# A change to a kernel

A Trainium2 kernel in raw Bass. Each change is traced through the code before it is run; then its result is given, and at the end why.

## The inputs

The reference program's inputs, by name, type and shape:

~~~text
x: float32 [16, 256, 128]
ctx_1024: float32 [16, 1601, 128]
fside_BxSxS2_0: float32 [16, 256, 1601]
mask_BxSxS2_ik1: int32 [16, 256, 1601]
L0_attn_W_qkv: float32 [384, 128]
L0_attn_b_qkv: float32 [384]
L0_attn_W_out: float32 [128, 128]
L0_attn_b_out: float32 [128]
L0_attn_weight_q: float32 [16, 3, 8]
L0_attn_weight_v: float32 [16, 3, 8]
L0_xattn_wq_k: float32 [128, 128]
L0_xattn_wq_b: float32 [128]
L0_xattn_wk_k: float32 [128, 128]
L0_xattn_wk_b: float32 [128]
L0_xattn_wv_k: float32 [128, 128]
L0_xattn_wv_b: float32 [128]
L0_xattn_wo_k: float32 [128, 128]
L0_xattn_wo_b: float32 [128]
L0_ffn_router_W: float32 [128, 15]
L0_ffn_router_b: float32 [15]
L0_ffn_sW1: float32 [128, 128]
L0_ffn_sb1: float32 [128]
L0_ffn_sW2: float32 [128, 128]
L0_ffn_sb2: float32 [128]
L0_ffn_eW1: float32 [15, 128, 128]
L0_ffn_eb1: float32 [15, 128]
L0_ffn_eW2: float32 [15, 128, 128]
L0_ffn_eb2: float32 [15, 128]
~~~

## The kernel

This version passes the check below. Parts that the changes do not touch are left out, as marked.

~~~python
from contextlib import ExitStack
import concourse.bass as bass
from concourse import mybir
F32 = mybir.dt.float32
BF16 = mybir.dt.bfloat16
I32 = mybir.dt.int32
ALU = mybir.AluOpType
ACT = mybir.ActivationFunctionType
AX_X = mybir.AxisListType.X
P = 128
EPS = 1e-5
TT = 4
# ... lines 13 to 21 left out
    def sb(self, name, shape, dt=F32):
        return self.stack.enter_context(self.nc.sbuf_tensor(f"{self.name}_{name}", shape, dt))
    def ps(self, name, shape, dt=F32):
        return self.stack.enter_context(self.nc.psum_tensor(f"{self.name}_{name}", shape, dt))
    def sem(self, name):
        return self.stack.enter_context(self.nc.semaphore(f"{self.name}_{name}"))
def pass_wait(eng, passed):
    eng.sem_inc(passed, 1)
def row_bcast(vec, n=P):
    return vec.rearrange("(a m) -> a m", a=1).to_broadcast([n, vec.shape[0]])
def column(vec):
    return vec.rearrange("(m a) -> m a", a=1)
def make_identity(pool, ident, zeroed, made):
    pool.memset(ident[:, :], 0.0).then_inc(zeroed, 1)
    pool.wait_ge(zeroed, 1)
    pool.affine_select(out=ident[:, :], in_=ident[:, :], compare_op=ALU.not_equal, fill=1.0,
                       base=0, pattern=[[-1, P]], channel_multiplier=1).then_inc(made, 1)
def wavelet_pass(nc, x, W_qkv, b_qkv, W_out, b_out, weight_q, weight_v, x1_dram):
    B, L, D = x.shape
    H, M, Dh = weight_q.shape
    chunks = B * L // CH
# ... lines 43 to 45 left out
    with Scope(nc, "wav") as s:
        ident = s.sb("ident", [P, P])
# ... lines 48 to 78 left out
        x1 = [s.sb(f"x1{u}", [P, TT, P]) for u in range(2)]
# ... lines 80 to 85 left out
        zeroed, ident_made, eps_set = s.sem("zeroed"), s.sem("ident_made"), s.sem("eps_set")
# ... lines 87 to 102 left out
        for k, w in enumerate((weight_q, weight_v)):
            loads.append((wqv_rows[:, k, :].rearrange("m (h d) -> m h d", h=H), w.rearrange("h m d -> m h d")))
# ... lines 105 to 114 left out
        def _(pool):
            make_identity(pool, ident, zeroed, ident_made)
            pool.memset(eps[:, :], EPS).then_inc(eps_set, 1)
            pool.memset(ones[:, :], 1.0).then_inc(eps_set, 1)
            pool.sem_inc(x1_free, 2)
            with pool.Fori(0, chunks // 2) as i:
                for u in range(2):
                    c = i * 2 + u
                    pool.wait_ge(x1_ready, c + 1)
                    pool.dma_start(x1_t[bass.ds(c, 1)].rearrange("c p t d -> (c p) t d"), x1[u][:, :, :]).then_inc(stored[u], 16)
                    pool.wait_ge(stored[u], i * 16 + 16)
                    pool.sem_inc(x1_free, 1)
        @block.tensor
        def _(pe):
            def turn(c, u):
# ... lines 130 to 132 left out
                for t in range(TT):
                    last = pe.transpose(ps_x[:, t * P:(t + 1) * P], xin[u][:, t, :], ident[:, :])
# ... lines 135 to 138 left out
            for k in range(3):
                pe.transpose(ps_w[:, k * P:(k + 1) * P], w_nat[:, k, :], ident[:, :])
            for k in range(2):
                last = pe.transpose(ps_w[:, 3 * P + k * M:3 * P + (k + 1) * M], wqv_rows[:, k, :], ident[0:M, 0:M])
# ... lines 143 to 151 left out
            def finish(c, u):
                pe.wait_ge(mixed_ready, c + 1)
                for t in range(TT):
# ... lines 155 to 157 left out
                    last = pe.matmul(ps_o[u][:, tile], xT[u][:, tile], ident[:, :], start=False, stop=True)
# ... lines 159 to 171 left out
        def _(act):
            def front(c, u):
# ... lines 174 to 176 left out
                act.activation(xT[u][:, :], ps_x[:, :], ACT.Copy).then_inc(xT_copied, 1)
                act.wait_ge(xT_copied, c + 1)
                act.sem_inc(x_free, 1)
# ... lines 180 to 188 left out
            act.sem_inc(x_free, 2)
# ... lines 190 to 201 left out
        def _(dve):
# ... lines 203 to 207 left out
            dve.tensor_tensor(w_c[:, :], wqv_c[:, 0:M], wqv_c[:, M:2 * M], ALU.mult).then_inc(step, 1)
            dve.wait_ge(step, 1)
            dve.tensor_scalar(coef[:, 0:2], w_c[:, 0:2], S ** 9, None, ALU.mult).then_inc(step, 1)
            dve.tensor_scalar(coef[:, 2:3], w_c[:, 2:3], S ** 6, None, ALU.mult).then_inc(step, 1)
            STEPS = 16
            def wavelet(c, u):
# ... lines 214 to 218 left out
                dve.tensor_tensor(d1[:, :, :], q[:, :, 0::2], q[:, :, 1::2], ALU.subtract).then_inc(step, 1)
                dve.wait_ge(step, at + 1)
                dve.tensor_tensor(a2[:, :, :], a1[:, :, 0::2], a1[:, :, 1::2], ALU.add).then_inc(step, 1)
                dve.tensor_tensor(d2[:, :, :], a1[:, :, 0::2], a1[:, :, 1::2], ALU.subtract).then_inc(step, 1)
                dve.wait_ge(step, at + 3)
                dve.tensor_tensor(a3[:, :, :], a2[:, :, 0::2], a2[:, :, 1::2], ALU.add).then_inc(step, 1)
                dve.tensor_tensor(d3[:, :, :], a2[:, :, 0::2], a2[:, :, 1::2], ALU.subtract).then_inc(step, 1)
                dve.scalar_tensor_tensor(out=p3[:, :], in0=d1[:, 0, :], scalar=S ** 3, in1=d1[:, 1, :],
                                         op0=ALU.mult, op1=ALU.mult).then_inc(step, 1)
                dve.wait_ge(step, at + 4)
                dve.scalar_tensor_tensor(out=p2[:, :], in0=d2[:, 0, :], scalar=coef[:, 2:3], in1=d2[:, 1, :],
                                         op0=ALU.mult, op1=ALU.mult).then_inc(step, 1)
                dve.wait_ge(step, at + 6)
                dve.scalar_tensor_tensor(out=p1[:, :], in0=d3[:, 0, :], scalar=coef[:, 1:2], in1=d3[:, 1, :],
                                         op0=ALU.mult, op1=ALU.mult).then_inc(step, 1)
                dve.scalar_tensor_tensor(out=p0[:, :], in0=a3[:, 0, :], scalar=coef[:, 0:1], in1=a3[:, 1, :],
                                         op0=ALU.mult, op1=ALU.mult).then_inc(step, 1)
                dve.wait_ge(step, at + 10)
                dve.tensor_tensor(r1[:, 0::2], p0[:, :], p1[:, :], ALU.add).then_inc(step, 1)
                dve.tensor_tensor(r1[:, 1::2], p0[:, :], p1[:, :], ALU.subtract).then_inc(step, 1)
                dve.wait_ge(step, at + 12)
                dve.tensor_tensor(r2[:, 0::2], r1[:, :], p2[:, :], ALU.add).then_inc(step, 1)
                dve.tensor_tensor(r2[:, 1::2], r1[:, :], p2[:, :], ALU.subtract).then_inc(step, 1)
                dve.wait_ge(step, at + 14)
                dve.tensor_tensor(mixed[u][:, 0::2], r2[:, :], p3[:, :], ALU.add).then_inc(step, 1)
                dve.tensor_tensor(mixed[u][:, 1::2], r2[:, :], p3[:, :], ALU.subtract).then_inc(step, 1)
                dve.wait_ge(step, at + 16)
                dve.sem_inc(mixed_ready, 1)
            def normalize(c, u):
                dve.wait_ge(o_ready, c + 1)
                for t in range(TT):
                    last = dve.bn_stats(stats[:, t, :], ps_o[u][:, t * P:(t + 1) * P])
                last.then_inc(stats_ready, 1)
                dve.wait_ge(stats_ready, c + 1)
                pass_wait(dve, passed)
                for t in range(TT):
                    last = dve.bn_aggr(mv[:, t, :], stats[:, t, :])
                last.then_inc(var_ready, 1)
                dve.wait_ge(std_ready, c + 1)
                dve.reciprocal(rstd[:, :], std[:, :]).then_inc(rstd_ready, 1)
                dve.wait_ge(rstd_ready, c + 1)
                dve.wait_ge(x1_free, c + 1)
                for t in range(TT):
                    last = dve.tensor_scalar(x1[u][:, t, :], ps_o[u][:, t * P:(t + 1) * P], mv[:, t, 0:1], rstd[:, t:t + 1],
                                             ALU.subtract, ALU.mult)
                last.then_inc(x1_ready, 1)
            wavelet(0, 0)
            with dve.Fori(0, PAIRS) as i:
                for u in range(2):
                    wavelet(i * 2 + (u + 1), 1 - u)
                    normalize(i * 2 + u, u)
            wavelet(chunks - 1, 1)
            normalize(chunks - 2, 0)
            normalize(chunks - 1, 1)
class CrossShapes:
    G, HG, DH, LAG, RING = 4, 4, 8, 3, 4
    MASKED = 72
    TOP = 96
    DVE_TILES = (6, 8, 10, 12)
    FILLS = ((0, 9), (0, 10), (0, 12), (1, 1))
    SWEEPS = ((0, 1), (2, 3), (4, 5), (6, 7), (8, 9), (10, 11), (12,), (13, 14), (15,), (), (), (), ())
def cross_jobs(first, last):
    jobs = {(g, t): [] for g in range(4) for t in range(13)}
    jobs[0, 2].append("f5")
# ... lines 283 to 291 stand in the diff
        for k, slot in enumerate([(0, 11), (0, 12), (1, 0), (1, 1)]):
            jobs[slot].append(f"k{k}")
        for k, slot in enumerate([(1, 12), (2, 4), (2, 12), (3, 3)]):
            jobs[slot].append(f"v{k}")
        jobs[1, 2].append("x1")
        jobs[1, 3].append("q")
        jobs[1, 4].append("count")
        jobs[1, 8].append("total")
        jobs[1, 10].append("row")
        for k in range(5):
            jobs[3, (5, 7, 8, 11, 12)[k]].append(f"f{k}")
    for g in range(4):
        if not (last and g == 3):
            jobs[g, 9].insert(0, "top")
    return jobs
PREPARE = (["ctx0", "ctx1", "ctx2", "ctx3", "x1"] + [f"k{k}" for k in range(4)]
           + ["q", "count", "total", "row"] + [f"v{k}" for k in range(4)] + [f"f{k}" for k in range(5)] + ["top"])
def cross_pass(nc, ctx, gate, mask, wq, bq, wk, bk, wv, bv, wo, bo, x1_dram, y2_dram):
    C = CrossShapes
    B, SK, D = ctx.shape
    SQ = gate.shape[1]
    QT = SQ // P
# ... lines 314 to 317 left out
    G, HG, DH, LAG, RING, MASKED, TOP = C.G, C.HG, C.DH, C.LAG, C.RING, C.MASKED, C.TOP
    H = G * HG
    UNITS = HG * QT * 2
    NEG = -998244352.0
    TWO_ONES = 1.0019378662109375
    SCALE = DH ** -0.5
    VW = H * (DH + 1) + 24
    SLOTS = G * KT
    N_DVE = len(C.DVE_TILES)
    N_POOL = KT - N_DVE
    with Scope(nc, "x") as s:
        ident = s.sb("ident", [P, P])
# ... lines 330 to 336 stand in the diff
        wo_sb = s.sb("wo_sb", [P, G, P])
        b_rows = s.sb("b_rows", [1, 2, P])
        b_perm = s.sb("b_perm", [1, 2, P])
        b_qk = s.sb("b_qk", [P, 2])
        bv_sb = s.sb("bv_sb", [P, P])
        bo_sb = s.sb("bo_sb", [P, P])
        nat = s.sb("nat", [P, QT, SK])
# ... lines 344 to 348 left out
        q_f = s.sb("q_f", [P, SQ])
        q_part = [s.sb(f"q_part{n}", [P, SQ], BF16) for n in range(3)]
        k_aug = s.sb("k_aug", [P, H, PK], BF16)
        q_aug = [s.sb(f"q_aug{u}", [P, H, SQ], BF16) for u in range(2)]
        neg = [s.sb(f"neg{u}", [P, QT, PK], BF16) for u in range(2)]
        gate_T = s.sb("gate_T", [P, KT, SQ])
        values = [s.sb(f"values{u}", [P, KT, VW]) for u in range(2)]
        x1_nat = [s.sb(f"x1_nat{u}", [P, QT, D]) for u in range(2)]
        x1_T = s.sb("x1_T", [P, SQ])
        weights = [s.sb(f"weights{r}", [P, HG, 2 * SQ]) for r in range(RING)]
        swept = [s.sb(f"swept{u}", [P, HALF[0]], BF16) for u in range(2)]
        top2 = s.sb("top2", [P, HG * QT, 2])
        top = s.sb("top", [P, HG * QT])
        top_r = s.sb("top_r", [HG * QT, P])
        top_part = [s.sb(f"top_part{n}", [HG * QT, P], BF16) for n in range(3)]
        seen = s.sb("seen", [P, 2, KT])
        seen_n = s.sb("seen_n", [P, 2])
        whole = s.sb("whole", [P, 2])
        fast = s.sb("fast", [P, 1])
        row_c = s.sb("row_c", [P, 2 * HG, KT])
# ... lines 369 to 376 stand in the diff
        ps_m = [s.ps(f"ps_m{u}", [P, 1024]) for u in range(2)]
        ps_o = s.ps("ps_o", [P, 2 * SQ])
        ps_misc = s.ps("ps_misc", [P, 512])
        w_loaded, zeroed, made, set_dve = s.sem("w_loaded"), s.sem("zeroed"), s.sem("made"), s.sem("set_dve")
        b_turned, b_ready = s.sem("b_turned"), s.sem("b_ready")
# ... lines 382 to 387 left out
        misc_ready, misc_read = s.sem("misc_ready"), s.sem("misc_read")
        s_ready = s.sem("s_ready")
        exp_ready = s.sem("exp_ready")
        gated_dve, gated_pool = s.sem("gated_dve"), s.sem("gated_pool")
        applied = s.sem("applied")
        o_copied = s.sem("o_copied")
# ... lines 394 to 400 stand in the diff
        neg_made, general_made = s.sem("neg_made"), s.sem("general_made")
        seen_ready, fast_ready, row_ready = s.sem("seen_ready"), s.sem("fast_ready"), s.sem("row_ready")
        y2_ready = s.sem("y2_ready")
        passed = s.sem("passed")
        N_SET = 10
        block = s.stack.enter_context(nc.Block())
        x1_t = x1_dram.rearrange("(b t p) d -> b p t d", t=QT, p=P)
        y2_t = y2_dram.rearrange("(b t p) d -> b p t d", t=QT, p=P)
        gate_t = gate.rearrange("b (t p) k -> b p t k", t=QT)
        mask_t = mask.rearrange("b (t p) k -> b p t k", t=QT)
# ... lines 411 to 415 left out
        def job_numbers(jobs, b, is_first):
            base = len(PREPARE) if is_first else (b - 1) * n_inner + (len(PREPARE) + n_first)
            number, k = {}, 0
            for slot, names in jobs.items():
                for place in range(len(names)):
                    number[slot, place] = base + k
                    k += 1
            return number, base + k
        def cycles(eng, prologue, cycle, epilogue):
            prologue()
            cycle(0, 0, first_jobs, True, False)
            with eng.Fori(0, (B - 2) // 2) as i:
                for v in range(2):
                    cycle(i * 2 + (1 + v), (1 + v) % 2, inner_jobs, False, False)
            cycle(B - 1, (B - 1) % 2, last_jobs, False, True)
            epilogue()
        def walk(jobs, b, is_first):
            number, _ = job_numbers(jobs, b, is_first)
            for g in range(G):
                for t in range(KT):
                    yield g, t, b * SLOTS + (g * KT + t), [(number[(g, t), k], j) for k, j in enumerate(jobs[g, t])]
        END_JOB = len(PREPARE) + n_first + (B - 2) * n_inner + sum(len(v) for v in last_jobs.values())
        @block.sync
        def _(sp):
# ... lines 440 to 444 left out
            sp.wait_ge(made, 6)
            for j in range(HG):
                sp.dma_start(wo_sb[32 * j:32 * j + DH, :, :],
                             wo.rearrange("(g j d) n -> j d g n", g=G, j=HG)[j]).then_inc(w_loaded, 16)
            def place_k_part(g, n):
                for c in (3 * n, 3 * n + 1, 3 * n + 2):
                    sp.dma_start(k_aug[DH * c:DH * c + DH, HG * g:HG * g + HG, :], k_part[n][32 * g:32 * g + 32, :])\
                      .then_inc(k_loaded[g], 16)
            def place_row(g):
                sp.dma_start(k_aug[MASKED:MASKED + 1, HG * g:HG * g + HG, :], row_bf[:, :]).then_inc(k_loaded[g], 16)
            def place_q_part(u, n):
                for c in (n, n + 3, n + 6):
                    sp.dma_start(q_aug[u][DH * c:DH * c + DH, :, :], q_part[n][:, :]).then_inc(q_loaded[u], 16)
            def place_k(b, g):
                if not (isinstance(b, int) and b == 0):
                    sp.wait_ge(s_ready, (b - 1) * (2 * SLOTS) + 2 * KT * (g + 1))
                    pass_wait(sp, passed)
                sp.wait_ge(part_made[2], b + 1)
                for n in range(3):
                    place_k_part(g, n)
                place_row(g)
# ... lines 466 to 469 left out
            def place_top(b, g, u):
                sp.wait_ge(top_split, b * G + (g + 1))
                for n in range(3):
                    sp.dma_start(q_aug[u][TOP + n:TOP + n + 1, HG * g:HG * g + HG, :], top_part[n][:, :])\
                      .then_inc(top_loaded[g % 2], 16)
            def prologue():
                sp.wait_ge(made, 8)
# ... lines 477 to 482 left out
                place_k(0, 1)
                place_k(0, 2)
                place_top(0, 0, 0)
            def cycle(b, u, jobs, is_first, is_last):
                place_k(b, 3)
                place_top(b, 1, u)
                place_top(b, 2, u)
# ... lines 490 to 511 stand in the diff
            pool.tensor_copy(ident_bf[:, :], ident[:, :]).then_inc(made, 1)
            pool.memset(wo_sb[:, :, :], 0.0).then_inc(made, 1)
            pool.wait_ge(made, 6)
            pool.memset(k_aug[64:TOP, :, :].bitcast(F32), 0.0).then_inc(made, 1)
            pool.wait_ge(made, 7)
            pool.memset(k_aug[TOP:P, :, :].bitcast(F32), TWO_ONES).then_inc(made, 1)
            def remainder(b, n):
                pool.wait_ge(part_made[n], b + 1)
                pool.tensor_tensor(q_f[:, :], q_f[:, :], q_part[n][:, :], ALU.subtract)
                pool.tensor_tensor(k_f, k_f, k_part[n][:, :], ALU.subtract).then_inc(rest_made[n], 1)
            def prologue():
                pool.wait_ge(made, 8)
                remainder(0, 0)
                remainder(0, 1)
            def cycle(b, u, jobs, is_first, is_last):
                for g, t, n, _ in walk(jobs, b, is_first):
                    if t not in C.DVE_TILES:
                        pool.wait_ge(exp_ready, n * 2 + 4)
                        w = weights[(g * KT + t) % RING]
                        pool.tensor_tensor(w[:, :, 0:SQ], w[:, :, SQ:],
                                           gate_T[:, t, :].unsqueeze(1).to_broadcast([P, HG, SQ]), ALU.mult)\
# ... lines 533 to 539 left out
        def _(act):
# ... lines 541 to 544 left out
            def load_ctx(b):
                c = ctx[b] if isinstance(b, int) else ctx[bass.ds(b, 1)].rearrange("b k d -> (b k) d")
                act.dma_start(ctx_nat[:, 0:KT - 1, :], c[0:(KT - 1) * P, :].rearrange("(t p) d -> p t d", p=P))\
                   .then_inc(ctx_loaded, 16)
                act.dma_start(ctx_nat[0:REST, KT - 1, :], c[(KT - 1) * P:SK, :]).then_inc(ctx_loaded, 16)
# ... lines 550 to 556 stand in the diff
                if name[0] == "f" and k < 6:
                    act.activation(gate_T[:, 2 * k:2 * k + 2, :].rearrange("p t q -> p (t q)"), ps_misc[:, :],
                                   ACT.Copy).then_inc(misc_read, 1)
                elif name == "f6":
                    act.activation(gate_T[0:REST, KT - 1, :], ps_misc[0:REST, 0:SQ], ACT.Copy).then_inc(misc_read, 1)
# ... lines 562 to 569 stand in the diff
                    n = PK // 4
                    act.activation(k_f[:, n * k:n * k + n], ps_misc[:, 0:n], ACT.Identity, bias=b_qk[:, 1:2])\
                       .then_inc(misc_read, 1)
                elif name == "q":
                    act.activation(q_f[:, :], ps_misc[:, 0:SQ], ACT.Identity, bias=b_qk[:, 0:1], scale=SCALE)\
                       .then_inc(misc_read, 1)
                elif name == "row":
                    act.activation(row_bf[:, :], ps_misc[0:HG * KT, 0:P], ACT.Copy).then_inc(misc_read, 1)
            def part(b, n, half, copied=0, u=0):
                lo, hi = half * PK // 2, (half + 1) * PK // 2
                if half:
                    act.activation(k_part[n][:, lo:hi], k_f[:, lo:hi], ACT.Copy).then_inc(part_made[n], 1)
# ... lines 582 to 584 left out
                else:
                    act.wait_ge(misc_read, copied)
# ... lines 587 to 590 left out
                act.activation(q_part[n][:, :], q_f[:, :], ACT.Copy)
                act.activation(k_part[n][:, lo:hi], k_f[:, lo:hi], ACT.Copy)
            def fill(b, u, piece):
                t, lo, hi = piece // 2, piece % 2 * HALF[0], SK if piece % 2 else HALF[0]
                act.wait_ge(mask_loaded, b * 16 + 16)
                act.activation(neg[u][:, t, lo:hi], nat_int[:, t, lo:hi], ACT.Copy, scale=-NEG, bias=NEG).then_inc(neg_made, 1)
            def next_gate(b):
                act.wait_ge(neg_made, b * (2 * QT) + 2 * QT)
                load_gate(b)
            def copy_sums(c, n):
                act.wait_ge(applied, n + (1 - LAG + RING))
                act.wait_ge(o_normed, c)
                act.activation(o_sb[:, :], ps_o[:, :], ACT.Copy).then_inc(o_copied, 1)
# ... lines 604 to 606 left out
            def prologue():
                act.sem_inc(exp_ready, 2)
                act.sem_inc(o_copied, 1)
# ... lines 610 to 612 left out
                for J, name in enumerate(PREPARE):
                    if name == "k0":
                        act.wait_ge(b_ready, 2)
                    if mine(name):
                        copy_job(J, name)
                    if name == "q":
                        part(0, 0, 0, J + 1)
                        part(0, 0, 1)
                        for piece in range(2 * QT):
                            fill(0, 0, piece)
# ... lines 623 to 625 left out
                    if name == "row":
                        for half in range(2):
                            part(0, 2, half)
            def cycle(b, u, jobs, is_first, is_last):
                for g, t, n, todo in walk(jobs, b, is_first):
# ... lines 631 to 637 left out
                    for pair in range(2):
                        act.wait_ge(s_ready, n * 2 + (pair + 1))
                        act.activation(w[:, 2 * pair:2 * pair + 2, SQ:], ps_s[pair][:, :].rearrange("p (h q) -> p h q", h=2),
                                       ACT.Exp).then_inc(exp_ready, 1)
                    for J, name in todo:
# ... lines 643 to 650 left out
                        if mine(name):
                            copy_job(J, name)
# ... lines 653 to 663 left out
                    if (g, t) in C.FILLS:
                        fill(b + 1, 1 - u, C.FILLS.index((g, t)))
                    if (g, t) == (1, 2):
                        next_gate(b + 1)
                    if (g, t) == (1, 4):
                        part(b + 1, 0, 1)
                    if (g, t) in ((1, 6), (1, 7)):
                        part(b + 1, 1, t - 6)
                    if (g, t) in ((1, 10), (1, 11)):
# ... lines 673 to 679 stand in the diff
        @block.vector
        def _(dve):
            def unit(b, g, u, k):
                h, qt, half = k // (2 * QT), k // 2 % QT, k % 2
                m = b * (G * UNITS) + (g * UNITS + k)
                lo, n = half * HALF[0], HALF[half]
                if k == 0:
                    dve.wait_ge(neg_made, b * (2 * QT) + 2 * QT)
                dve.wait_ge(m_ready, m + 1)
                pass_wait(dve, passed)
                dve.tensor_tensor_reduce(out=swept[k % 2][:, 0:n], in0=ps_m[k % 2][:, 0:n], in1=neg[u][:, qt, lo:lo + n],
                                         scale=1.0, scalar=-3.0e38, op0=ALU.add, op1=ALU.max,
                                         accum_out=top2[:, h * QT + qt, half:half + 1]).then_inc(m_read, 1)
            def join(b, g):
                dve.wait_ge(m_read, b * (G * UNITS) + ((g + 1) * UNITS + 2))
                dve.tensor_tensor(top[:, :], top2[:, :, 0], top2[:, :, 1], ALU.max).then_inc(top_ready, 1)
            def split(J, b, g):
                x = ps_misc[0:HG * QT, 0:P]
                c = b * G + g
# ... lines 699 to 710 stand in the diff
                dve.tensor_scalar(seen[:, 1, :], ps_misc[:, 0:KT], SQ * NEG, None, ALU.is_le).then_inc(misc_read, 1)
                dve.wait_ge(misc_read, J + 1)
                dve.tensor_reduce(seen_n[:, :], seen[:, :, :], AX_X, ALU.add).then_inc(seen_ready, 1)
            def total(J, b, u):
                dve.wait_ge(misc_ready, J + 1)
                dve.tensor_reduce(whole[:, 0:1], ps_misc[:, 0:2], AX_X, ALU.add)
                dve.tensor_scalar(whole[:, 1:2], ps_misc[:, 0:1], 1.0, None, ALU.is_ge).then_inc(misc_read, 1)
                dve.wait_ge(misc_read, J + 1)
                dve.scalar_tensor_tensor(out=fast[:, :], in0=whole[:, 0:1], scalar=float(PK), in1=whole[:, 1:2],
                                         op0=ALU.is_ge, op1=ALU.mult).then_inc(fast_ready, 1)
                dve.wait_ge(fast_ready, b + 1)
                dve.tensor_scalar(row_c[:, :, :], seen[:, 1, :].unsqueeze(1).to_broadcast([P, 2 * HG, KT]), fast[:, 0:1], NEG, ALU.mult, ALU.mult).then_inc(row_ready, 1)
                dve.tensor_scalar(general[u][:, :], fast[:, :], -1.0, 1.0, ALU.mult, ALU.add).then_inc(general_made, 1)
            def add_bias(J, k, u):
                n = 4 if k < KT // 4 else KT % 4
                dve.wait_ge(misc_ready, J + 1)
                dve.tensor_tensor(values[u][:, 4 * k:4 * k + n, 0:H * (DH + 1)].rearrange("p t (h e) -> p t h e", h=H)[:, :, :, 0:DH],
# ... lines 728 to 738 stand in the diff
                dve.tensor_tensor(y2[:, :, :], ps_misc[:, 0:QT * D].rearrange("p (t d) -> p t d", t=QT),
                                  bo_sb[:, :].unsqueeze(1).to_broadcast([P, QT, D]), ALU.add).then_inc(misc_read, 1)
                dve.wait_ge(misc_read, J + 1)
                dve.tensor_tensor(y2[:, :, :], y2[:, :, :], x1_nat[u][:, :, :], ALU.add).then_inc(y2_ready, 1)
            def prologue():
                dve.wait_ge(w_loaded, 16 * (7 + HG))
                for dst, src in ((b_perm, b_rows), (w_sb, w_nat)):
                    dve.tensor_copy(dst[:, 0, :].rearrange("p (d h) -> p h d", d=DH),
                                    src[:, 0, :].rearrange("p (h d) -> p h d", d=DH)).then_inc(set_dve, 1)
                    dve.tensor_copy(dst[:, 1, :].rearrange("p (g d a) -> p g a d", g=G, d=DH),
                                    src[:, 1, :].rearrange("p (g a d) -> p g a d", g=G, a=HG)).then_inc(set_dve, 1)
# ... lines 750 to 752 left out
                dve.tensor_scalar(b_qk[:, 0:1], ps_o[:, 0:1], SCALE, None, ALU.mult).then_inc(b_ready, 1)
# ... lines 754 to 759 left out
                dve.sem_inc(m_read, 2)
# ... lines 761 to 773 left out
            def cycle(b, u, jobs, is_first, is_last):
                for g, t, n, todo in walk(jobs, b, is_first):
# ... lines 776 to 781 left out
                    if t in C.DVE_TILES:
                        dve.wait_ge(exp_ready, n * 2 + 4)
                        w = weights[(g * KT + t) % RING]
                        dve.tensor_tensor(w[:, :, 0:SQ], w[:, :, SQ:],
                                          gate_T[:, t, :].unsqueeze(1).to_broadcast([P, HG, SQ]), ALU.mult)\
                           .then_inc(gated_dve, 1)
                    for J, name in todo:
                        if name[0] == "v":
                            add_bias(J, int(name[1]), 1 - u)
                        if name == "count":
                            count(J, b + 1)
                        if name == "total":
                            total(J, b + 1, 1 - u)
# ... lines 795 to 806 stand in the diff
            def unit(b, g, u, k):
                h, qt, half = HG * g + k // (2 * QT), k // 2 % QT, k % 2
                m = b * (G * UNITS) + (g * UNITS + k)
                lo, n = half * HALF[0], HALF[half]
                if k == 0:
# ... lines 812 to 814 left out
                for x in (0, 512):
                    last = pe.matmul(ps_m[k % 2][:, x:min(x + 512, n)], q_aug[u][0:TOP, h, qt * P:(qt + 1) * P],
                                     k_aug[0:TOP, h, lo + x:lo + min(x + 512, n)], start=True, stop=True)
                last.then_inc(m_ready, 1)
            def scores(b, g, t, n, u, general_way):
# ... lines 820 to 822 left out
                for pair in range(2):
                    pe.wait_ge(exp_ready, n * 2 + (pair + 1))
                    for j in range(2):
                        h = HG * g + 2 * pair + j
                        dst = ps_s[pair][:, j * SQ:(j + 1) * SQ]
# ... lines 828 to 831 left out
                        for qt in range(QT):
                            pe.matmul(dst[:, qt * P:(qt + 1) * P], neg[u][:, qt, tile], ident_bf[:, :], start=False, stop=False)
                        last = pe.matmul(dst, k_aug[TOP:TOP + 3, h, tile], q_aug[u][TOP:TOP + 3, h, :], start=False, stop=True)
                    last.then_inc(s_ready, 1)
            def apply(c, g, t, n, u):
# ... lines 837 to 844 left out
                for j in range(HG):
                    h = HG * g + j
                    last = pe.matmul(ps_o[32 * j:32 * j + 32, :], values[u][:, t, (DH + 1) * h:(DH + 1) * h + 32],
                                     weights[(g * KT + t) % RING][:, j, :], start=(t == 0), stop=(t == KT - 1))
                last.then_inc(applied, 1)
            def job(J, name, b, u, c=None):
# ... lines 851 to 855 left out
                if name == "x1":
                    pe.wait_ge(x1_loaded[u], b * 8 + (16 - 8 * u))
                if name == "count":
                    pe.wait_ge(neg_made, b * (2 * QT) + 2 * QT)
                if name == "total":
                    pe.wait_ge(seen_ready, b + 1)
                if name == "row":
# ... lines 863 to 865 left out
                if name[:3] == "den":
                    pe.wait_ge(o_copied, c + 2)
                if name == "out":
                    pe.wait_ge(o_normed, c + 1)
                pe.wait_ge(misc_read, J)
                if name[0] == "f":
                    for j in range(2 if k < 6 else 1):
                        for qt in range(QT):
                            w = P if k < 6 else REST
                            at = (QT * j + qt) * P
                            last = pe.transpose(ps_misc[0:w, at:at + P], nat[:, qt, (2 * k + j) * P:(2 * k + j) * P + w], ident[:, :])
                elif name[:3] == "ctx":
                    for j in range(4 if k < 3 else 1):
                        w = P if k < 3 else REST
                        last = pe.transpose(ps_misc[:, j * P:j * P + w], ctx_nat[0:w, 4 * k + j, :], ident[0:w, 0:w])
                elif name == "x1":
                    for qt in range(QT):
                        last = pe.transpose(ps_misc[:, qt * P:(qt + 1) * P], x1_nat[u][:, qt, :], ident[:, :])
                elif name[0] == "k":
                    n = PK // 4
                    last = pe.matmul(ps_misc[:, 0:n], w_sb[:, 1, :], ctx_T[:, n * k:n * k + n], start=True, stop=True)
                elif name == "q":
                    last = pe.matmul(ps_misc[:, 0:SQ], w_sb[:, 0, :], x1_T[:, :], start=True, stop=True)
                elif name[0] == "v":
                    for j in range(4 if k < KT // 4 else KT % 4):
                        last = pe.matmul(ps_misc[:, j * P:(j + 1) * P], ctx_T[:, (4 * k + j) * P:(4 * k + j + 1) * P], wv_sb[:, :],
                                         start=True, stop=True)
                elif name == "count":
                    for t in range(KT):
                        for qt in range(QT):
                            last = pe.matmul(ps_misc[:, t:t + 1], neg[u][:, qt, t * P:(t + 1) * P], ones_bf[:, :],
                                             start=(qt == 0), stop=(qt == QT - 1))
                elif name == "total":
                    last = pe.matmul(ps_misc[:, 0:2], ones[:, :], seen_n[:, :], start=True, stop=True)
                elif name == "row":
                    last = pe.transpose(ps_misc[0:2 * HG * KT, 0:P], row_c[:, :, :].rearrange("p h t -> p (h t)"), ident[:, :])
# ... lines 902 to 908 stand in the diff
                            last = pe.matmul(ps_misc[:, qt * D:(qt + 1) * D], o_T[:, g, qt * P:(qt + 1) * P], wo_sb[:, g, :],
                                             start=(g == 0), stop=(g == G - 1))
                last.then_inc(misc_ready, 1)
            def prologue():
                pe.sem_inc(applied, RING)
                pe.wait_ge(made, 5)
                for J, name in enumerate(PREPARE):
                    if name == "x1":
                        pe.wait_ge(w_loaded, 16 * (7 + HG))
# ... lines 918 to 923 left out
                    if name == "f0":
                        pe.wait_ge(made, 8)
# ... lines 926 to 930 left out
                    job(J, name, 0, 0, 0)
            def outline(b, u, jobs, is_first, is_last, general_way):
                for g, t, n, todo in walk(jobs, b, is_first):
                    ahead = (b, g + 1, u) if g < G - 1 else (b + 1, 0, 1 - u)
                    scores(b, g, t, n, u, general_way)
                    if not (is_last and g == G - 1):
                        for k in C.SWEEPS[t][0:1]:
                            unit(*ahead, k)
                    for J, name in todo:
                        if name in ("f5", "f6"):
# ... lines 941 to 947 stand in the diff
                        else:
                            job(J, name, b + 1, 1 - u)
                    if not (is_last and g == G - 1):
                        for k in C.SWEEPS[t][1:]:
                            unit(*ahead, k)
# ... lines 953 to 955 left out
                    elif not is_first:
                        apply(b * G - 1, G - 1, KT + back, n - LAG, 1 - u)
            def cycle(b, u, jobs, is_first, is_last):
# ... lines 959 to 961 left out
                with pe.If_eq(pe.to_reg(any_mask), 0):
                    outline(b, u, jobs, is_first, is_last, False)
                with pe.Else():
                    outline(b, u, jobs, is_first, is_last, True)
            def epilogue():
# ... lines 967 to 973 stand in the diff
    K = 3
    chunks = y2_dram.shape[0] // CH
    JOBS = E + 1
    y2_t = y2_dram.rearrange("(c t p) d -> c p t d", t=TT, p=P)
    out_t = out.rearrange("b l d -> (b l) d").rearrange("(c t p) d -> c p t d", t=TT, p=P)
    with Scope(nc, "moe") as s:
        ident = s.sb("ident", [P, P])
# ... lines 981 to 1023 left out
        zeroed, ident_made, set_up = s.sem("zeroed"), s.sem("ident_made"), s.sem("set_up")
# ... lines 1025 to 1056 left out
        def _(pool):
            make_identity(pool, ident, zeroed, ident_made)
# ... lines 1059 to 1061 left out
            pool.affine_select(out=earlier[:, :, :], in_=earlier[:, :, :], compare_op=ALU.is_gt, fill=0.0,
                               base=0, pattern=[[1, E], [-1, E]], channel_multiplier=0).then_inc(set_up, 1)
            pool.sem_inc(res_free, 2)
            with pool.Fori(0, chunks // 2) as i:
                for u in range(2):
# ... lines 1067 to 1070 left out
                    pool.sem_inc(res_free, 1)
        @block.tensor
        def _(pe):
# ... lines 1074 to 1086 left out
            def turn_x2(c, u):
                pe.wait_ge(x2_ready, c + 1)
                for t in range(TT):
                    last = pe.transpose(ps_x[:, t * P:(t + 1) * P], x2[:, t, :], ident[:, :])
# ... lines 1091 to 1097 left out
            def turn_cw(c, u):
                pe.wait_ge(cw_ready, c + 1)
                for t in range(TT):
                    last = pe.transpose(ps_x[0:E, t * P:(t + 1) * P], cw[u][:, t, :], ident[:, :])
                last.then_inc(cwT_ready, 1)
            def chunk(c, u, prepare):
                for e in range(JOBS):
                    if e + 1 < JOBS:
                        hidden(c * JOBS + (e + 1), e + 1, u)
                    elif prepare:
# ... lines 1108 to 1119 left out
            pe.transpose(ps_x[:, 0:JOBS], b1_rows[:, :], ident[0:JOBS, 0:JOBS]).then_inc(b1_ready, 1)
# ... lines 1121 to 1131 left out
        def _(act):
# ... lines 1133 to 1139 left out
            def copy_x2T(c, u):
                act.wait_ge(x2T_ready, c + 1)
                act.activation(x2T[u][:, :], ps_x[:, :], ACT.Copy).then_inc(x2T_copied, 1)
# ... lines 1143 to 1145 left out
            def copy_cwT(c, u):
                act.wait_ge(cwT_ready, c + 1)
                act.activation(cwT[u][:, :], ps_x[0:E, :], ACT.Copy).then_inc(cwT_copied, 1)
# ... lines 1149 to 1168 left out
            act.sem_inc(h_copied, 2)
            act.sem_inc(o_ready, 2)
# ... lines 1171 to 1173 left out
            act.activation(b1[:, :], ps_x[:, 0:JOBS], ACT.Copy).then_inc(b1_copied, 1)
# ... lines 1175 to 1184 left out
        def _(dve):
            PREP = 11
            def over(ap, n):
                return ap.unsqueeze(2).to_broadcast([P, TT, n])
            def variance(c, u, base):
# ... lines 1190 to 1193 left out
                dve.wait_ge(step, base + 1)
# ... lines 1195 to 1198 left out
            def normalize(c, u, base):
                dve.wait_ge(std_ready, c + 1)
                dve.reciprocal(rstd[:, :], std[:, :]).then_inc(step, 1)
                dve.wait_ge(step, base + 2)
                for t in range(TT):
                    last = dve.tensor_scalar(x2[:, t, :], yin[u][:, t, :], mv[:, t, 0:1], rstd[:, t:t + 1],
                                             ALU.subtract, ALU.mult)
                last.then_inc(x2_ready, 1)
                dve.wait_ge(x2_ready, c + 1)
                dve.tensor_tensor(acc[u][:, :, :], x2[:, :, :], b2_shared[:, :].unsqueeze(1).to_broadcast([P, TT, D]),
                                  ALU.add).then_inc(step, 1)
                dve.sem_inc(yin_free, 1)
            def shift(c, base):
                dve.wait_ge(router_ready, c + 1)
                dve.tensor_tensor(logit[:, :, :], ps_r[:, 0:TT * E].rearrange("p (t e) -> p t e", t=TT),
                                  b_router[:, :].unsqueeze(1).to_broadcast([P, TT, E]), ALU.add).then_inc(step, 1)
                dve.wait_ge(step, base + 4)
                dve.tensor_reduce(peak[:, :], logit[:, :, :], AX_X, ALU.max).then_inc(step, 1)
                dve.wait_ge(step, base + 5)
                dve.tensor_tensor(shifted[:, :, :], logit[:, :, :], over(peak[:, :], E), ALU.subtract).then_inc(shifted_ready, 1)
            def weigh(c, u, base, stage):
                other = prob[:, :, :].unsqueeze(2).to_broadcast([P, TT, E, E])
                own = prob[:, :, :].unsqueeze(3).to_broadcast([P, TT, E, E])
                if stage == 0:
                    dve.wait_ge(exp_ready, c + 1)
                    dve.tensor_reduce(total[:, :], expd[:, :, :], AX_X, ALU.add).then_inc(step, 1)
                    dve.wait_ge(step, base + 6)
                    dve.reciprocal(inv_total[:, :], total[:, :]).then_inc(step, 1)
                    dve.wait_ge(step, base + 7)
                    dve.tensor_tensor(prob[:, :, :], expd[:, :, :], over(inv_total[:, :], E), ALU.mult).then_inc(step, 1)
                if stage == 1:
                    dve.wait_ge(step, base + 8)
# ... lines 1231 to 1233 left out
                if stage == 3:
                    dve.wait_ge(step, base + 9)
                    for t in range(TT):
                        last = dve.tensor_tensor(tied[:, t, :, :], tied[:, t, :, :], earlier[:, :, :], ALU.mult)
                    last.then_inc(step, 1)
                if stage == 4:
                    dve.wait_ge(step, base + 11)
                    dve.tensor_tensor(above[:, :, :, :], above[:, :, :, :], tied[:, :, :, :], ALU.add).then_inc(above_ready, 1)
                if stage == 5:
# ... lines 1243 to 1245 left out
                    dve.scalar_tensor_tensor(out=cw[u][:, :, :], in0=rank[:, :, :], scalar=float(K), in1=prob[:, :, :],
                                             op0=ALU.is_lt, op1=ALU.mult).then_inc(cw_ready, 1)
# ... lines 1248 to 1257 left out
            def normalize_sum(c, u):
                dve.wait_ge(std2_ready, c + 1)
                dve.reciprocal(rstd2[:, :], std2[:, :]).then_inc(fin_step, 1)
                dve.wait_ge(fin_step, c * 2 + 2)
                dve.wait_ge(res_free, c + 1)
                for t in range(TT):
                    last = dve.tensor_scalar(res[u][:, t, :], acc[u][:, t, :], mv2[:, t, 0:1], rstd2[:, t:t + 1],
                                             ALU.subtract, ALU.mult)
# ... lines 1266 to 1298 left out
            dve.sem_inc(yin_free, 2)
            dve.sem_inc(o_read, 2)
# ... lines 1301 to 1318 left out
def decoder_layer(nc, a, out, scratch_kind="Internal"):
    B, L, D = a["x"].shape
# ... lines 1321 to 1342 left out
~~~

## The check

Each version is built for the chip and then run in the instruction-level simulator with its race detector on. The run must end, and the outputs must be finite and agree with the reference within bounds. A version can fail by a data race, a semaphore race, a deadlock, NaN or inf, wrong values, a read of memory that it has not written, or a refusal by the build. The simulator fills memory that was never written with NaN and refuses most reads of bytes that still belong to an earlier tile.

## Change 1, to the kernel above

~~~diff
--- before.py
+++ after.py
@@ -283,9 +283,11 @@
     jobs[0, 3].append("f6")
     if not first:
         jobs[0, 5].append("den3")
+        jobs[0, 6].append("inv3")
         jobs[0, 7].append("out")
     for g in range(3):
-        jobs[g + 1, 10 if g else 5].append(f"den{g}")
+        jobs[g + 1, 9 if g else 5].append(f"den{g}")
+        jobs[g + 1, 10 if g else 6].append(f"inv{g}")
     if not last:
         for k, slot in enumerate([(0, 4), (0, 6), (0, 8), (0, 10)]):
             jobs[slot].append(f"ctx{k}")
@@ -330,7 +332,7 @@
         ident_bf = s.sb("ident_bf", [P, P], BF16)
         ones = s.sb("ones", [P, P])
         ones_bf = s.sb("ones_bf", [P, 1], BF16)
-        spread = s.sb("spread", [P, P])
+        pick = s.sb("pick", [P, HG])
         w_nat = s.sb("w_nat", [P, 2, P])
         w_sb = s.sb("w_sb", [P, 2, P])
         wv_sb = s.sb("wv_sb", [P, P])
@@ -369,8 +371,7 @@
         row_bf = s.sb("row_bf", [HG * KT, P], BF16)
         general = [s.sb(f"general{u}", [P, 1], I32) for u in range(2)]
         o_sb = s.sb("o_sb", [P, 2 * SQ])
-        total_sb = s.sb("total_sb", [P, SQ])
-        inv = s.sb("inv", [P, SQ])
+        inv = s.sb("inv", [P, QT, HG])
         o_T = s.sb("o_T", [P, G, SQ])
         y2 = s.sb("y2", [P, QT, D])
         ps_s = [s.ps(f"ps_s{u}", [P, 2 * SQ]) for u in range(2)]
@@ -394,7 +395,6 @@
         o_normed = s.sem("o_normed")
         m_ready = s.sem("m_ready")
         m_read = s.sem("m_read")
-        inv_ready = s.sem("inv_ready")
         top_ready, top_step, top_split = s.sem("top_ready"), s.sem("top_step"), s.sem("top_split")
         part_made = [s.sem(f"part_made{n}") for n in range(3)]
         rest_made = [s.sem(f"rest_made{n}") for n in range(2)]
@@ -490,22 +490,21 @@
                 if not is_last:
                     place_q(b + 1, 1 - u)
                     place_k(b + 1, 0)
-                    place_k(b + 1, 1)
                 place_top(b, 3, u)
                 if not is_last:
+                    place_k(b + 1, 1)
                     place_k(b + 1, 2)
                     place_top(b + 1, 0, 1 - u)
             cycles(sp, prologue, cycle, lambda: None)
         @block.gpsimd
         def _(pool):
             pool.memset(ident[:, :], 0.0).then_inc(zeroed, 1)
-            pool.memset(spread[:, :], 0.0).then_inc(zeroed, 1)
+            pool.memset(pick[:, :], 0.0).then_inc(zeroed, 1)
             pool.wait_ge(zeroed, 2)
             pool.affine_select(out=ident[:, :], in_=ident[:, :], compare_op=ALU.not_equal, fill=1.0,
                                base=0, pattern=[[-1, P]], channel_multiplier=1).then_inc(made, 1)
-            by_head = spread[:, :].rearrange("p (j m) -> p j m", j=HG)
-            pool.affine_select(out=by_head, in_=by_head, compare_op=ALU.not_equal, fill=1.0,
-                               base=-DH, pattern=[[-32, HG], [0, 32]], channel_multiplier=1).then_inc(made, 1)
+            pool.affine_select(out=pick[:, :], in_=pick[:, :], compare_op=ALU.not_equal, fill=1.0,
+                               base=-DH, pattern=[[-32, HG]], channel_multiplier=1).then_inc(made, 1)
             pool.memset(ones[:, :], 1.0).then_inc(made, 1)
             pool.memset(ones_bf[:, :], 1.0).then_inc(made, 1)
             pool.wait_ge(made, 1)
@@ -550,7 +549,7 @@
             def load_x1(b, u):
                 act.dma_start(x1_nat[u][:, :, :], one(x1_t, b)).then_inc(x1_loaded[u], 16)
             def mine(name):
-                return name[0] in "fk" or name in ("x1", "q", "row") or name[:3] in ("ctx", "den")
+                return name[0] in "fk" or name in ("x1", "q", "row") or name[:3] == "ctx"
             def copy_job(J, name):
                 k = int(name[-1]) if name[-1].isdigit() else 0
                 act.wait_ge(misc_ready, J + 1)
@@ -562,8 +561,6 @@
                 elif name[:3] == "ctx":
                     n = 4 * P if k < 3 else REST
                     act.activation(ctx_T[:, 4 * P * k:4 * P * k + n], ps_misc[:, 0:n], ACT.Copy).then_inc(misc_read, 1)
-                elif name[:3] == "den":
-                    act.activation(total_sb[:, :], ps_misc[:, 0:SQ], ACT.Copy).then_inc(misc_read, 1)
                 elif name == "x1":
                     act.activation(x1_T[:, :], ps_misc[:, 0:SQ], ACT.Copy).then_inc(misc_read, 1)
                 elif name[0] == "k":
@@ -673,7 +670,6 @@
                         part(b + 1, 2, t - 10)
             def epilogue():
                 copy_sums(B * G - 1, B * SLOTS - 1 + LAG)
-                copy_job(END_JOB, "den3")
                 store(B - 1)
                 act.wait_ge(y2_stored, 16 * B)
             cycles(act, prologue, cycle, epilogue)
@@ -699,12 +695,13 @@
                 dve.wait_ge(misc_ready, J + 1)
                 dve.tensor_scalar(top_part[0][:, :], x, -1.0, None, ALU.mult).then_inc(top_step, 1)
                 dve.wait_ge(top_step, c * 2 + 1)
+                dve.scalar_tensor_tensor(out=top_part[1][:, :], in0=x, scalar=-1.0, in1=top_part[0][:, :],
+                                         op0=ALU.mult, op1=ALU.subtract)
                 dve.scalar_tensor_tensor(out=top_r[:, :], in0=x, scalar=-1.0, in1=top_part[0][:, :],
-                                         op0=ALU.mult, op1=ALU.subtract).then_inc(misc_read, 1)
-                dve.wait_ge(misc_read, J + 1)
-                dve.tensor_copy(top_part[1][:, :], top_r[:, :]).then_inc(top_step, 1)
+                                         op0=ALU.mult, op1=ALU.subtract).then_inc(top_step, 1)
                 dve.wait_ge(top_step, c * 2 + 2)
-                dve.tensor_tensor(top_part[2][:, :], top_r[:, :], top_part[1][:, :], ALU.subtract).then_inc(top_split, 1)
+                dve.scalar_tensor_tensor(out=top_part[2][:, :], in0=top_r[:, :], scalar=1.0, in1=top_part[1][:, :],
+                                         op0=ALU.mult, op1=ALU.subtract).then_inc(top_split, 1)
             def count(J, b):
                 dve.wait_ge(misc_ready, J + 1)
                 dve.tensor_scalar(seen[:, 0, :], ps_misc[:, 0:KT], 0.0, None, ALU.is_equal)
@@ -728,11 +725,14 @@
                                   ps_misc[:, 0:n * P].rearrange("p (t h d) -> p t h d", t=n, h=H),
                                   bv_sb[:, :].rearrange("p (h d) -> p h d", h=H).unsqueeze(1).to_broadcast([P, n, H, DH]),
                                   ALU.add).then_inc(misc_read, 1)
+            def invert(J, c):
+                dve.wait_ge(misc_ready, J + 1)
+                dve.reciprocal(inv[:, :, :], ps_misc[:, 0:QT * HG].rearrange("p (t j) -> p t j", t=QT)).then_inc(misc_read, 1)
             def normalize(J, c, g):
+                dve.wait_ge(misc_ready, J + 1)
+                dve.tensor_tensor(o_T[:, g, :], o_sb[:, 0:SQ], ps_misc[:, 0:SQ], ALU.mult).then_inc(misc_read, 1)
                 dve.wait_ge(misc_read, J + 1)
-                dve.reciprocal(inv[:, :], total_sb[:, :]).then_inc(inv_ready, 1)
-                dve.wait_ge(inv_ready, c + 1)
-                dve.tensor_tensor(o_T[:, g, :], o_sb[:, 0:SQ], inv[:, :], ALU.mult).then_inc(o_normed, 1)
+                dve.sem_inc(o_normed, 1)
             def residual(J, b, u):
                 dve.wait_ge(misc_ready, J + 1)
                 dve.wait_ge(y2_stored, b * 16)
@@ -795,12 +795,15 @@
                         if name == "top":
                             split(J, *ahead[:2])
                         if name[:3] == "den":
+                            invert(J, b * G + (g - 1))
+                        if name[:3] == "inv":
                             normalize(J, b * G + (g - 1), int(name[3]))
                         if name == "out":
                             residual(J, b - 1, 1 - u)
             def epilogue():
-                normalize(END_JOB, B * G - 1, G - 1)
-                residual(END_JOB + 1, B - 1, (B - 1) % 2)
+                invert(END_JOB, B * G - 1)
+                normalize(END_JOB + 1, B * G - 1, G - 1)
+                residual(END_JOB + 2, B - 1, (B - 1) % 2)
             cycles(dve, prologue, cycle, epilogue)
         @block.tensor
         def _(pe):
@@ -902,7 +905,13 @@
                 elif name == "top":
                     last = pe.transpose(ps_misc[0:HG * QT, 0:P], top[:, :], ident[:, :])
                 elif name[:3] == "den":
-                    last = pe.matmul(ps_misc[:, 0:SQ], spread[:, :], o_sb[:, SQ:], start=True, stop=True)
+                    for qt in range(QT):
+                        last = pe.matmul(ps_misc[:, qt * HG:(qt + 1) * HG], o_sb[:, SQ + qt * P:SQ + (qt + 1) * P],
+                                         pick[:, :], start=True, stop=True)
+                elif name[:3] == "inv":
+                    for qt in range(QT):
+                        last = pe.matmul(ps_misc[:, qt * P:(qt + 1) * P], inv[:, qt, :].unsqueeze(2).to_broadcast([P, HG, 32]),
+                                         ident[:, :], start=True, stop=True)
                 elif name == "out":
                     for qt in range(QT):
                         for g in range(G):
@@ -941,7 +950,7 @@
                             job(J, name, b, u)
                         elif name == "top":
                             job(J, name, None, None, b * G + (g + 1))
-                        elif name[:3] == "den":
+                        elif name[:3] in ("den", "inv"):
                             job(J, name, None, None, b * G + (g - 1))
                         elif name == "out":
                             job(J, name, None, None, b * G - 1)
@@ -967,7 +976,8 @@
                 for back in range(LAG):
                     apply(B * G - 1, G - 1, KT - LAG + back, B * SLOTS - LAG + back, (B - 1) % 2)
                 job(END_JOB, "den3", None, None, B * G - 1)
-                job(END_JOB + 1, "out", None, None, B * G - 1)
+                job(END_JOB + 1, "inv3", None, None, B * G - 1)
+                job(END_JOB + 2, "out", None, None, B * G - 1)
             cycles(pe, prologue, cycle, epilogue)
 def experts_pass(nc, y2_dram, router_W, router_b, sW1, sb1, sW2, sb2, eW1, eb1, eW2, eb2, out):
     E, D, H = eW1.shape
~~~

### Trace

**Step 1. Hunks in order.**
- `cross_jobs`: adds `inv` jobs. den3 stays at (0,5), inv3 goes to (0,6). den0 is at (1,5) and inv0 at (1,6). den1 and den2 move from slot 10 to 9, with inv1 and inv2 at 10.
- `spread` [P,P] becomes `pick` [P,HG].
- `total_sb` is dropped and `inv` becomes [P,QT,HG].
- Semaphore `inv_ready` is dropped.
- SP cycle: `place_k(b + 1, 1)` moves behind `place_top(b, 3, u)`.
- Pool setup: memset and affine_select now act on `pick`.
- ACT: `mine`, `copy_job` and the epilogue lose den.
- DVE `split`: `top_part[1]` is computed from PSUM, and the increments change on `top_step` and `misc_read`.
- DVE: new `invert`; `normalize` reads ps_misc and raises `o_normed` through `sem_inc`.
- DVE dispatch and epilogue follow this. PE gets new den and inv matmuls, with dispatch and epilogue to match.

**Step 2. Setup counts.** Does pick's setup keep `zeroed` and `made`? There are two memsets on `zeroed` with a wait for 2, and two affine_selects on `made`, as before. The select gives 1.0 where p - 8 - 32j = 0, so pick[32j+8, j] = 1, which is row DH of each 32-row head block. Counts are unchanged, and `pick` is fully written before PE's `pe.wait_ge(made, 5)`.

**Step 3. Den arithmetic.** For each qt, the stationary operand is o_sb[:, SQ+qt·128 : +128] and the moving operand is pick [128,4]. The output ps_misc[q, qt·4+j] is the sum of head j for query q. Each of the QT groups has start=True and stop=True and disjoint columns, so nothing accumulates across them. `reciprocal` reads QT·HG columns, exactly those written. The shapes close.

**Step 4. Inv arithmetic.** The stationary operand is inv[:, qt, :] broadcast to [P, 4, 32], which is 128 columns, and the moving operand is ident. The output at row 32j+r, column q is inv[q, qt, j], the per-head factor laid out like o_sb[:, 0:SQ]. `normalize` multiplies o_sb (SBUF) by ps_misc (PSUM), so only one tensor input is from PSUM, which VectorE may read. The partition dimension is one row per step and the broadcast lies in a free dimension, so the access pattern is sound.

**Step 5. Order around inv.** Could PE read `inv` before DVE wrote it? The job after den runs `pe.wait_ge(misc_read, J)`, and `invert` attaches that increment to the reciprocal itself. Could the next den overwrite `inv` too early? It also needs `misc_read` past the inv job, which follows PE's read. For the removed `inv_ready` wait, the replacement path is misc_ready J+1 of the inv job. `o_normed` is raised after `dve.wait_ge(misc_read, J + 1)`, so o_T is complete when "out" or `copy_sums` sees it.

**Step 6. SP order.** place_top(b,3) waits for top_split b·G+4, raised in group 2 of cycle b. place_k(b+1,1) waits for s_ready (b)(2·SLOTS)+4·KT, the end of group 1. Its data are first used by units of (b+1, 1), which run in group 0 of cycle b+1. Moving it later creates no circular need in the printed lines; the waits at 466 to 469 are left out.

**Step 7. Split operands.** top_part[1] = (x·-1) - top_part[0] is stored as bf16 and top_r is the same value in fp32. top_part[0] is complete by `dve.wait_ge(top_step, c * 2 + 1)`. Then `top_step` is raised by top_r, and the wait c·2+2 is met: two increments per call, as before. The top_part[1] write carries no increment of its own. It sits in front of top_r's instruction on a strict FIFO engine, and its reader comes after top_r's completion wait. Values match the old formula.

**Step 8. Split's misc_read.** Every job is numbered, and PE opens each with `pe.wait_ge(misc_read, J)`. That needs exactly one misc_read increment per finished job. Where does "top" raise it now? The old text had `.then_inc(misc_read, 1)` on the top_r instruction, then a wait for J+1. In the new text the first instruction raises top_step, top_part[1] raises nothing, top_r raises top_step and top_part[2] raises top_split. No misc_read remains in `split`. The dispatch is `if name == "top": split(J, *ahead[:2])` with no increment beside it. ACT's `mine` accepts f, k, x1, q, row and ctx, so ACT does not copy "top" either.

**Step 9. First trips with numbers.** PREPARE holds ctx 4, x1 1, k 4, q 1, count 1, total 1, row 1, v 4, f 5 and top 1, which is 23 jobs numbered 0 to 22. Jobs 0 to 21 raise misc_read to 22. Job 22 is "top": PE waits for 22 and passes, then raises misc_ready to 23. DVE's split runs and raises top_step twice and top_split once; misc_read stays 22. In cycle 0 `job_numbers` has base 23, and the first slot holding a job is (0,2) with "f5", J = 23. PE waits for misc_read ≥ 23.

**Step 10. Can anything else supply it?** ACT's f5 copy waits for misc_ready 24, which PE raises only after its f5 job. Later DVE jobs wait for still higher misc_ready. DVE prologue lines 761 to 773 are left out but unchanged. An extra increment there would have made the old count exceed the job number. Even one spare would not help, since (g,9) holds another "top" in each group and each loses one more.

**Step 11. What stands still.** PE is in order, so later scores never issue. ACT then waits for s_ready, pool for exp_ready, DVE for m_ready, and SP for a later top_split. Nothing ends the wait.

**Step 12. Remaining places.** Epilogue numbers END_JOB, +1 and +2 agree between PE and DVE. At (2,9) the list is top, den1, and at (2,10) inv1, with no job between den and inv. At (0,6) inv3 precedes ctx1. `last` is defined in both new branches. A bank conflict on ps_misc before the stall is not visible, since PE never starts job 23.

**Step 13. Weighing.** The new matrices and their ordering hold up. The missing misc_read increment in `split` is met on every schedule, at the first job of the first cycle, before any den or inv runs. No earlier fault is seen in the printed lines. The forecast is that PE waits for ever on misc_read at 23 with the count at 22.

Verdict before the run: it deadlocks (chance of passing: 3 in 100).

### Result

The version was refused by the build.

~~~text
AssertionError: matmul: the stationary operand (lhsT) lowers to [[8, 128], [1, 4], [0, 32]], which must be a [K, M] pattern with exactly one free dimension (got 3 dims including the partition dim); slice or rearrange lhsT so its free dims merge (the compiler back end: "RHS AP can only have one free dimension")
  line 426, in cycles: cycle(0, 0, first_jobs, True, False)
  line 972, in cycle: outline(b, u, jobs, is_first, is_last, False)
  line 954, in outline: job(J, name, None, None, b * G + (g - 1))
  line 913, in job: last = pe.matmul(ps_misc[:, qt * P:(qt + 1) * P], inv[:, qt, :].unsqueeze(2).to_broadcast([P, HG, 32]),
~~~

## Trying a fix

The build refuses the `inv` matmul's stationary operand, `[[8, 128], [1, 4], [0, 32]]`: 128 partitions of 8 elements, then 4 heads, each repeated 32 times. Steps 1 and 0 cannot merge, so two free dimensions remain where one is allowed. The change's `inv[:, qt, :].unsqueeze(2).to_broadcast([P, HG, 32])` brings this about; step 4 wrongly called it sound. A repair needs one free dimension and the same replicated rows. One matmul per head, into partitions 32j to 32j+31 as in `apply`, needs no wide tile and keeps the eight-column reciprocal. Steps 8 to 10 found a second fault that the refusal hides: `split` raises no `misc_read`. Restoring it on `top_r`, and moving the second `top_step` to `top_part[1]`, keeps both counts; the last write must then wait for both.

~~~diff
--- before.py
+++ after.py
@@ -697,8 +697,9 @@
                 dve.wait_ge(top_step, c * 2 + 1)
                 dve.scalar_tensor_tensor(out=top_part[1][:, :], in0=x, scalar=-1.0, in1=top_part[0][:, :],
-                                         op0=ALU.mult, op1=ALU.subtract)
+                                         op0=ALU.mult, op1=ALU.subtract).then_inc(top_step, 1)
                 dve.scalar_tensor_tensor(out=top_r[:, :], in0=x, scalar=-1.0, in1=top_part[0][:, :],
-                                         op0=ALU.mult, op1=ALU.subtract).then_inc(top_step, 1)
+                                         op0=ALU.mult, op1=ALU.subtract).then_inc(misc_read, 1)
                 dve.wait_ge(top_step, c * 2 + 2)
+                dve.wait_ge(misc_read, J + 1)
                 dve.scalar_tensor_tensor(out=top_part[2][:, :], in0=top_r[:, :], scalar=1.0, in1=top_part[1][:, :],
                                          op0=ALU.mult, op1=ALU.subtract).then_inc(top_split, 1)
@@ -911,6 +912,7 @@
                 elif name[:3] == "inv":
                     for qt in range(QT):
-                        last = pe.matmul(ps_misc[:, qt * P:(qt + 1) * P], inv[:, qt, :].unsqueeze(2).to_broadcast([P, HG, 32]),
-                                         ident[:, :], start=True, stop=True)
+                        for j in range(HG):
+                            last = pe.matmul(ps_misc[32 * j:32 * j + 32, qt * P:(qt + 1) * P],
+                                             inv[:, qt, j:j + 1].to_broadcast([P, 32]), ident[:, :], start=True, stop=True)
                 elif name == "out":
                     for qt in range(QT):
~~~

Each stationary operand becomes 128 partitions with one free dimension of 32 at step 0, and the four outputs fill the 128 partitions that `normalize` reads. Every group starts and stops alone. `split` again raises `misc_read` once and `top_step` twice, so job 23 can begin. No tile or semaphore is added. The main risks are a refusal of the zero step in the stationary operand and a further fault in the left-out lines; passing is likely. Chance of passing: 80 in 100.

The patched version passed the check.

The run confirms both hunks together, in the check only, not on a chip; the `split` hunk is not proven alone. The patch cures the refusal and gives up only wide products: one per `qt` becomes four. "must then wait for both" is false: `count` reads `seen[:, 0, :]` after waiting for its second instruction's increment, so `misc_read` alone would do, and the second `top_step` wait is more order than needed.

## Why change 1 failed

The message itself gives the rule: a stationary operand must lower to a [K, M] pattern with exactly one free dimension. The emitter applies it while the program is being built. Before the change the stationary operand of the den job was `spread[:, :]`, a plain tile with one free dimension, and `top_r` carried the `misc_read` increment. For that second fault the rule is that each numbered job raises `misc_read` once, because `job` runs `pe.wait_ge(misc_read, J)` before its first write to `ps_misc`.

On a chip. The build refuses this version, so no program exists and nothing reaches a chip.

The trace in hindsight. Step 4 went wrong. It noted "128 columns" and concluded that "the broadcast lies in a free dimension, so the access pattern is sound". It checked the partition dimension and the values, but assumed that a stationary operand may have several free dimensions. The nearby operands `w_sb[:, 1, :]` and `o_sb[:, SQ + qt * P:SQ + (qt + 1) * P]` each have one.

Steps 8 to 10 trace a real second fault in the code, which no run showed, since the build ended first. The patched version does not have it. Step 11 names the wrong wait for ACT: PE issues the scores of slot (0,2) before job 23, so by the printed lines ACT gets past `s_ready` there and stops in the f5 copy at `act.wait_ge(misc_ready, J + 1)`, the wait that step 10 names. Step 13 put it first, though a refusal by the build precedes any run, and its statement that the new matrices "hold up" is false.

To carry over. When a change gives matmul a new stationary operand, for example one made with `unsqueeze` and `to_broadcast`, write out its step and count per dimension and check that the free dimensions merge into one. Do this before tracing semaphores, since a build refusal comes ahead of any hang.
